# A change to a kernel

A Trainium2 kernel in raw Bass. Each change is traced through the code before it is run; then its result is given, and at the end why.

## The inputs

From the reference program:

~~~python
kernel_name = 'mk_rec_standalone_d1_rec_r8_22fc6d'
~~~

The reference program's inputs, by name, type and shape:

~~~text
r_dense: float32 [2048, 16]
r_sparse: int32 [2048, 32]
L0_rec_tables: float32 [32, 6250, 64]
L0_rec_Wz: float32 [256, 32, 64]
L0_rec_bz: float32 [256]
L0_rec_Wpi: float32 [256, 32, 32]
L0_rec_bpi: float32 [256]
L0_rec_Wpo: float32 [256, 64, 64]
L0_rec_bpo: float32 [256]
L0_rec_B1: float32 [256]
L0_rec_W1: float32 [272, 256]
L0_rec_b1: float32 [256]
L0_rec_W2: float32 [256, 128]
L0_rec_b2: float32 [128]
L0_rec_W3: float32 [128, 1]
L0_rec_b3: float32 [1]
~~~

## The kernel

This version passes the check below.

~~~python
from contextlib import ExitStack
import concourse.bass as bass
from concourse import mybir
ALU = mybir.AluOpType
ACT = mybir.ActivationFunctionType
F32 = mybir.dt.float32
I32 = mybir.dt.int32
AX_X = mybir.AxisListType.X
P = 128
NQ = 4
DMA_INC = 16
def build_rec(nc, sparse_t, dense_t, tables, wz_t, wpi_t, wpo_a, wpo_b, w1, w2, w3,
              bias_cols, b3, ident, field_base, out):
    F, V, E = tables.shape
    B = out.shape[0]
    D1 = w1.shape[1]
    L2 = w2.shape[1]
    DD = w1.shape[0] - D1
    TB = P
    NT = B // TB
    SPC = P // F
    CALLS = TB // SPC
    CQ = CALLS // NQ
    PQ = CQ // 2
    SQ = PQ * SPC
    HALF = TB // 2
    FH = F // 2
    JW = F // 4
    NR = E // 4 + 1
    DH = D1 // P
    assert E == 64 and F == 32 and DH == 2 and L2 == P and NT % 2 == 0
    rows = tables.rearrange("f v e -> (f v) e")
    with ExitStack() as ctx:
        def sb(name, shape, dt=F32):
            return ctx.enter_context(nc.sbuf_tensor(name, shape, dt))
        def pb(name, shape):
            return ctx.enter_context(nc.psum_tensor(name, shape, F32))
        def sem(name):
            return ctx.enter_context(nc.semaphore(name))
        id_sb = sb("id_sb", [P, P])
        base_sb = sb("base_sb", [P, 1], I32)
        wz_sb = sb("wz_sb", [P, FH, D1])
        wpi_sb = sb("wpi_sb", [P, JW, D1])
        wpo_sb = sb("wpo_sb", [P, NR, D1])
        wpo_mirror = sb("wpo_mirror", [P, NR, D1])
        w1_sb = sb("w1_sb", [P, DH, D1])
        w1_dense = sb("w1_dense", [DD, D1])
        w2_sb = sb("w2_sb", [P, DH, L2])
        w3_sb = sb("w3_sb", [P, 1])
        bias_sb = sb("bias_sb", [P, bias_cols.shape[1]])
        b3_sb = sb("b3_sb", [1, 1])
        l1_bias = sb("l1_bias", [P, DH])
        l1_half = sb("l1_half", [P, 2, DH])
        dense_sb = sb("dense_sb", [DD, B])
        y_sb = sb("y_sb", [1, B])
        tanh_warm = sb("tanh_warm", [P, 1])
        raw = sb("raw", [P, NT * CALLS], I32)
        wrap = sb("wrap", [P, NT * CALLS])
        clamped = sb("clamped", [P, NT * CALLS], I32)
        row_no = sb("row_no", [P, 2, CALLS], I32)
        pool_scratch = sb("pool_scratch", [P, 1], I32)
        emb = sb("emb", [P, 2, CALLS, E])
        embT = sb("embT", [P, NQ, PQ * P])
        linT = sb("linT", [P, 2, FH, TB])
        gram = sb("gram", [P, 2, JW, TB])
        s_half = sb("s_half", [P, HALF])
        s_twice = sb("s_twice", [P, TB])
        s_rot = sb("s_rot", [P, NR, TB])
        pairs = sb("pairs", [P, NR, TB])
        l1 = sb("l1", [P, DH, TB])
        h1 = sb("h1", [P, DH, TB])
        h2 = sb("h2", [P, TB])
        s_dram = nc.dram_tensor("s_scratch", [P, TB], F32, kind="Internal").ap()
        ps_t = pb("ps_t", [P, 2, PQ * P])
        ps_g = pb("ps_g", [P, 2, CQ, P])
        ps_a = pb("ps_a", [P, 4, TB])
        ps_b = pb("ps_b", [P, 4, TB])
        ps_l1 = [ps_a[:, 0, :], ps_b[:, 0, :]]
        ps_h1 = [ps_a[:, 1, :], ps_a[:, 2, :]]
        ps_h2 = ps_b[:, 1, :]
        ps_y = ps_b[0:1, 2, :]
        raw_loaded = sem("raw_loaded")
        raw_rest_loaded = sem("raw_rest_loaded")
        base_loaded = sem("base_loaded")
        id_loaded = sem("id_loaded")
        wz_loaded = sem("wz_loaded")
        wpi_loaded = sem("wpi_loaded")
        wpo_loaded = sem("wpo_loaded")
        mlp_loaded = sem("mlp_loaded")
        bias_loaded = sem("bias_loaded")
        rows_step = sem("rows_step")
        bias_step = sem("bias_step")
        wpo_summed = sem("wpo_summed")
        row_no_ready = sem("row_no_ready")
        pool_gate = sem("pool_gate")
        gathered = [[sem(f"gathered{b}{j}") for j in range(NQ)] for b in range(2)]
        transposed = sem("transposed")
        embT_ready = sem("embT_ready")
        lin_ready = sem("lin_ready")
        sum_ready = sem("sum_ready")
        gram_done = sem("gram_done")
        gram_lo_moved = sem("gram_lo_moved")
        gram_hi_moved = sem("gram_hi_moved")
        s_ready = sem("s_ready")
        s_stored = sem("s_stored")
        rot_loaded = sem("rot_loaded")
        pairs_ready = sem("pairs_ready")
        l1_done = sem("l1_done")
        l1_ready = sem("l1_ready")
        layer1_done = sem("layer1_done")
        h1_ready = sem("h1_ready")
        layer2_done = sem("layer2_done")
        h2_ready = sem("h2_ready")
        layer3_done = sem("layer3_done")
        y_ready = sem("y_ready")
        out_stored = sem("out_stored")
        def quarter(t, j):
            return t * NQ + (j + 1)
        block = ctx.enter_context(nc.Block())
        @block.sync
        def _(sp):
            sp.dma_start(raw[:, 0:CALLS], sparse_t[:, 0:CALLS]).then_inc(raw_loaded, DMA_INC)
            sp.dma_start(base_sb[:], field_base).then_inc(base_loaded, DMA_INC)
            sp.dma_start(raw[:, CALLS:], sparse_t[:, CALLS:]).then_inc(raw_rest_loaded, DMA_INC)
            sp.dma_start(id_sb[:], ident).then_inc(id_loaded, DMA_INC)
            sp.dma_start(bias_sb[:], bias_cols).then_inc(bias_loaded, DMA_INC)
            sp.dma_start(wz_sb[:], wz_t).then_inc(wz_loaded, DMA_INC)
            sp.dma_start(wpi_sb[:], wpi_t).then_inc(wpi_loaded, DMA_INC)
            sp.dma_start(wpo_sb[:], wpo_a).then_inc(wpo_loaded, DMA_INC)
            sp.dma_start(wpo_mirror[:], wpo_b).then_inc(wpo_loaded, DMA_INC)
            sp.dma_start(w1_sb[:], w1[0:D1, :].rearrange("(c p) n -> p c n", p=P)).then_inc(mlp_loaded, DMA_INC)
            sp.dma_start(w1_dense[:], w1[D1:, :]).then_inc(mlp_loaded, DMA_INC)
            sp.dma_start(w2_sb[:], w2.rearrange("(c p) n -> p c n", p=P)).then_inc(mlp_loaded, DMA_INC)
            sp.dma_start(w3_sb[:], w3).then_inc(mlp_loaded, DMA_INC)
            sp.dma_start(dense_sb[:], dense_t).then_inc(mlp_loaded, DMA_INC)
            sp.dma_start(b3_sb[:], b3.rearrange("(a n) -> a n", a=1)).then_inc(mlp_loaded, DMA_INC)
            def rotate(t):
                sp.wait_ge(s_ready, t + 1)
                sp.dma_start(s_dram, s_twice[:]).then_inc(s_stored, DMA_INC)
                sp.wait_ge(s_stored, (t + 1) * DMA_INC)
                for h in range(2):
                    n = NR - h
                    src = bass.AP(tensor=s_dram.tensor, offset=h * TB,
                                  ap=[[TB, E], [2 * TB, n], [1, TB]])
                    sp.dma_start(s_rot[h * E:(h + 1) * E, 0:n, :], src).then_inc(rot_loaded, DMA_INC)
            with sp.Fori(0, NT) as t:
                rotate(t)
            sp.wait_ge(y_ready, 1 + NT)
            sp.dma_start(out.rearrange("(a n) -> a n", a=1), y_sb[:]).then_inc(out_stored, DMA_INC)
            sp.wait_ge(out_stored, DMA_INC)
        @block.gpsimd
        def _(pool):
            pool.wait_ge(base_loaded, DMA_INC)
            pool.wait_ge(rows_step, 3)
            def gather(t, parity, first=False):
                if not first:
                    pool.wait_ge(transposed, quarter(t - 2, NQ - 1))
                nc.gpsimd.tensor_tensor(row_no[:, parity, :], clamped[:, bass.ds(t * CALLS, CALLS)],
                                        base_sb[:, 0:1].to_broadcast([P, CALLS]), ALU.add).then_inc(row_no_ready, 1)
                pool.wait_ge(row_no_ready, t + 1)
                nc.gpsimd.tensor_tensor(pool_scratch[:], base_sb[:], base_sb[:], ALU.add).then_inc(pool_gate, 1)
                for c in range(CALLS):
                    nc.gpsimd.indirect_dma_start(
                        out=emb[:, parity, c, :], out_offset=None, in_=rows,
                        in_offset=bass.IndirectOffsetOnAxis(ap=row_no[:, parity, c:c + 1], axis=0),
                    ).then_inc(gathered[parity][c // CQ], DMA_INC)
            gather(0, 0, first=True)
            pool.wait_ge(rows_step, 6)
            gather(1, 1, first=True)
            with pool.Fori(0, NT // 2 - 1) as u:
                gather(u * 2 + 2, 0)
                gather(u * 2 + 3, 1)
        @block.tensor
        def _(pe):
            def transposes(t, parity, use, j):
                pe.wait_ge(gathered[parity][j], use * (CQ * DMA_INC))
                if not (isinstance(t, int) and t == 0 and j < 2):
                    pe.wait_ge(embT_ready, quarter(t, j - 2))
                for k in range(PQ):
                    c = j * CQ + 2 * k
                    mm = nc.tensor.transpose(ps_t[:, j % 2, k * P:(k + 1) * P],
                                             emb[:, parity, c:c + 2, :].rearrange("p c e -> p (c e)"), id_sb[:])
                mm.then_inc(transposed, 1)
            def grams(t, j):
                pe.wait_ge(embT_ready, quarter(t, j))
                if not (isinstance(t, int) and t == 0 and j < 2):
                    pe.wait_ge(gram_lo_moved, quarter(t, j - 2))
                    pe.wait_ge(gram_hi_moved, quarter(t, j - 2))
                for k in range(PQ):
                    for h in range(2):
                        x = embT[h * E:(h + 1) * E, j, k * P:(k + 1) * P]
                        mm = nc.tensor.matmul(ps_g[:, j % 2, h * PQ + k, :], x, x, start=True, stop=True)
                mm.then_inc(gram_done, 1)
            def contract_linear(t, parity):
                pe.wait_ge(lin_ready, quarter(t, NQ - 1))
                for d in range(DH):
                    if d == 1:
                        pe.wait_ge(y_ready, t + 1)
                    for f in range(FH):
                        nc.tensor.matmul(ps_l1[d], wz_sb[:, f, d * P:(d + 1) * P], linT[:, parity, f, :],
                                         start=(f == 0), stop=False)
            def contract_inner(t, parity):
                pe.wait_ge(gram_lo_moved, quarter(t, NQ - 1))
                pe.wait_ge(gram_hi_moved, quarter(t, NQ - 1))
                for d in range(DH):
                    for j in range(JW):
                        nc.tensor.matmul(ps_l1[d], wpi_sb[:, j, d * P:(d + 1) * P], gram[:, parity, j, :],
                                         start=False, stop=False)
            def contract_outer(t, d):
                if d == 0:
                    pe.wait_ge(pairs_ready, t + 1)
                for c in range(NR):
                    k = P if c < NR - 1 else E
                    mm = nc.tensor.matmul(ps_l1[d], wpo_sb[0:k, c, d * P:(d + 1) * P], pairs[0:k, c, :],
                                          start=False, stop=(c == NR - 1))
                if d == DH - 1:
                    mm.then_inc(l1_done, 1)
            def layer1(t):
                pe.wait_ge(l1_ready, t + 1)
                for m in range(DH):
                    for k in range(DH):
                        nc.tensor.matmul(ps_h1[m], w1_sb[:, k, m * P:(m + 1) * P], l1[:, k, :],
                                         start=(k == 0), stop=False)
                    mm = nc.tensor.matmul(ps_h1[m], w1_dense[:, m * P:(m + 1) * P],
                                          dense_sb[:, bass.ds(t * TB, TB)], start=False, stop=True)
                mm.then_inc(layer1_done, 1)
            def layer2(t):
                pe.wait_ge(h1_ready, t + 1)
                for k in range(DH):
                    mm = nc.tensor.matmul(ps_h2, w2_sb[:, k, :], h1[:, k, :], start=(k == 0), stop=(k == DH - 1))
                mm.then_inc(layer2_done, 1)
            def layer3(t):
                pe.wait_ge(h2_ready, t + 1)
                nc.tensor.matmul(ps_y, w3_sb[:], h2[:], start=True, stop=True).then_inc(layer3_done, 1)
            def step(t, parity, use, contract=True):
                prev = t - 1
                transposes(t, parity, use, 0)
                if contract:
                    contract_linear(prev, 1 - parity)
                grams(t, 0)
                transposes(t, parity, use, 1)
                if contract:
                    contract_inner(prev, 1 - parity)
                    contract_outer(prev, 0)
                grams(t, 1)
                transposes(t, parity, use, 2)
                if contract:
                    contract_outer(prev, 1)
                grams(t, 2)
                transposes(t, parity, use, 3)
                if contract:
                    layer1(prev)
                grams(t, 3)
                if contract:
                    layer2(prev)
                    layer3(prev)
            pe.wait_ge(id_loaded, DMA_INC)
            step(0, 0, 1, contract=False)
            pe.wait_ge(wz_loaded, DMA_INC)
            pe.wait_ge(wpi_loaded, DMA_INC)
            pe.wait_ge(wpo_summed, 2)
            pe.wait_ge(mlp_loaded, 6 * DMA_INC)
            with pe.Fori(0, NT // 2 - 1) as u:
                step(u * 2 + 1, 1, u + 1)
                step(u * 2 + 2, 0, u + 2)
            step(NT - 1, 1, NT // 2)
            t = NT - 1
            contract_linear(t, 1)
            contract_inner(t, 1)
            contract_outer(t, 0)
            contract_outer(t, 1)
            layer1(t)
            layer2(t)
            layer3(t)
        def move_gram(copy, parity, j, quadrants):
            for q in quadrants:
                for r in range(4):
                    for_halves = ps_g[q * F:(q + 1) * F, j % 2, :, q * F + r * JW:q * F + (r + 1) * JW]
                    dst = gram[r * F:(r + 1) * F, parity, :, :].rearrange(
                        "p j (h n q) -> p q h n j", h=2, q=SPC)[:, q, :, j * PQ:(j + 1) * PQ, :]
                    last = copy(dst, for_halves.rearrange("p (h n) j -> p h n j", h=2))
            return last
        @block.vector
        def _(dve):
            def clamp_rows(lo, hi, done):
                nc.vector.tensor_scalar(wrap[:, lo:hi], raw[:, lo:hi], 0.0, float(V),
                                        ALU.is_lt, ALU.mult).then_inc(rows_step, 1)
                dve.wait_ge(rows_step, done + 1)
                nc.vector.tensor_tensor(wrap[:, lo:hi], raw[:, lo:hi], wrap[:, lo:hi],
                                        ALU.add).then_inc(rows_step, 1)
                dve.wait_ge(rows_step, done + 2)
                nc.vector.tensor_scalar(clamped[:, lo:hi], wrap[:, lo:hi], 0.0, float(V - 1),
                                        ALU.max, ALU.min).then_inc(rows_step, 1)
            dve.wait_ge(raw_loaded, DMA_INC)
            clamp_rows(0, CALLS, 0)
            dve.wait_ge(raw_rest_loaded, DMA_INC)
            clamp_rows(CALLS, NT * CALLS, 3)
            dve.wait_ge(bias_loaded, DMA_INC)
            nc.vector.tensor_tensor(l1_half[:, 0, :], bias_sb[:, 0:DH], bias_sb[:, DH:2 * DH],
                                    ALU.add).then_inc(bias_step, 1)
            nc.vector.tensor_tensor(l1_half[:, 1, :], bias_sb[:, 2 * DH:3 * DH], bias_sb[:, 3 * DH:4 * DH],
                                    ALU.add).then_inc(bias_step, 1)
            dve.wait_ge(bias_step, 2)
            nc.vector.tensor_tensor(l1_bias[:], l1_half[:, 0, :], l1_half[:, 1, :], ALU.add).then_inc(bias_step, 1)
            def quarter_in(t, parity, j):
                dve.wait_ge(transposed, quarter(t, j))
                if not (isinstance(t, int) and t == 0):
                    dve.wait_ge(lin_ready, quarter(t - 1, j))
                nc.vector.tensor_copy(embT[:, j, :], ps_t[:, j % 2, :]).then_inc(embT_ready, 1)
                dve.wait_ge(embT_ready, quarter(t, j))
                nc.vector.reduce_sum(s_half[:, j * SQ:(j + 1) * SQ],
                                     embT[:, j, :].rearrange("p (s f) -> p s f", f=F), AX_X).then_inc(sum_ready, 1)
            def quarter_gram(t, parity, j):
                dve.wait_ge(gram_done, quarter(t, j))
                move_gram(nc.vector.tensor_copy, parity, j, (0, 1)).then_inc(gram_lo_moved, 1)
            def spread_sums(t):
                dve.wait_ge(sum_ready, quarter(t, NQ - 1))
                for h in range(2):
                    for g in range(2):
                        last = nc.vector.tensor_copy(s_twice[g * E:(g + 1) * E, h * HALF:(h + 1) * HALF],
                                                     s_half[h * E:(h + 1) * E, :])
                last.then_inc(s_ready, 1)
            def form_pairs(t):
                dve.wait_ge(rot_loaded, (t * 2 + 2) * DMA_INC)
                nc.vector.tensor_tensor(pairs[:, 0:NR - 1, :], s_rot[:, 0:NR - 1, :],
                                        s_twice[:].unsqueeze(1).to_broadcast([P, NR - 1, TB]), ALU.mult)
                nc.vector.tensor_tensor(pairs[0:E, NR - 1, :], s_rot[0:E, NR - 1, :], s_twice[0:E, :],
                                        ALU.mult).then_inc(pairs_ready, 1)
            def bias_l1(t):
                dve.wait_ge(l1_done, t + 1)
                for d in range(DH):
                    last = nc.vector.tensor_scalar(l1[:, d, :], ps_l1[d], l1_bias[:, d:d + 1], None, ALU.add)
                last.then_inc(l1_ready, 1)
            def step(t, parity, contract=True):
                prev = t - 1
                quarter_in(t, parity, 0)
                quarter_gram(t, parity, 0)
                quarter_in(t, parity, 1)
                if contract:
                    form_pairs(prev)
                quarter_gram(t, parity, 1)
                quarter_in(t, parity, 2)
                if contract:
                    bias_l1(prev)
                quarter_gram(t, parity, 2)
                quarter_in(t, parity, 3)
                spread_sums(t)
                quarter_gram(t, parity, 3)
            step(0, 0, contract=False)
            dve.wait_ge(wpo_loaded, 2 * DMA_INC)
            nc.vector.tensor_tensor(wpo_sb[0:E, 1:NR - 1, :], wpo_sb[0:E, 1:NR - 1, :],
                                    wpo_mirror[0:E, 1:NR - 1, :], ALU.add).then_inc(wpo_summed, 1)
            nc.vector.tensor_tensor(wpo_sb[E:P, 0:NR - 1, :], wpo_sb[E:P, 0:NR - 1, :],
                                    wpo_mirror[E:P, 0:NR - 1, :], ALU.add).then_inc(wpo_summed, 1)
            dve.wait_ge(bias_step, 3)
            with dve.Fori(0, NT // 2 - 1) as u:
                step(u * 2 + 1, 1)
                step(u * 2 + 2, 0)
            step(NT - 1, 1)
            form_pairs(NT - 1)
            bias_l1(NT - 1)
        @block.scalar
        def _(act):
            b1_col = [bias_sb[:, 4 * DH + m:4 * DH + m + 1] for m in range(DH)]
            b2_col = bias_sb[:, 5 * DH:5 * DH + 1]
            def quarter_linear(t, parity, j):
                act.wait_ge(embT_ready, quarter(t, j))
                for h in range(2):
                    for g in range(2):
                        src = embT[h * E:(h + 1) * E, j, :].rearrange(
                            "p (s g f) -> p g f s", g=2, f=FH)[:, g]
                        s0 = h * HALF + j * SQ
                        last = nc.scalar.copy(linT[g * E:(g + 1) * E, parity, :, s0:s0 + SQ], src)
                last.then_inc(lin_ready, 1)
            def quarter_gram(t, parity, j):
                act.wait_ge(gram_done, quarter(t, j))
                move_gram(nc.scalar.copy, parity, j, (2, 3)).then_inc(gram_hi_moved, 1)
            def tanh1(t):
                act.wait_ge(layer1_done, t + 1)
                for m in range(DH):
                    last = nc.scalar.activation(h1[:, m, :], ps_h1[m], ACT.Tanh, bias=b1_col[m])
                last.then_inc(h1_ready, 1)
            def tanh2(t):
                act.wait_ge(layer2_done, t + 1)
                nc.scalar.activation(h2[:], ps_h2, ACT.Tanh, bias=b2_col).then_inc(h2_ready, 1)
            def store_y(t):
                act.wait_ge(layer3_done, t + 1)
                nc.scalar.activation(y_sb[:, bass.ds(t * TB, TB)], ps_y, ACT.Identity,
                                     bias=b3_sb[:, 0:1]).then_inc(y_ready, 1)
            def step(t, parity, contract=True):
                prev = t - 1
                for j in range(NQ):
                    quarter_linear(t, parity, j)
                    if contract and j == NQ - 1:
                        tanh1(prev)
                    quarter_gram(t, parity, j)
                if contract:
                    tanh2(prev)
                    store_y(prev)
            act.wait_ge(id_loaded, DMA_INC)
            nc.scalar.activation(tanh_warm[:], id_sb[:, 0:1], ACT.Tanh).then_inc(y_ready, 1)
            step(0, 0, contract=False)
            act.wait_ge(bias_loaded, DMA_INC)
            act.wait_ge(mlp_loaded, 6 * DMA_INC)
            with act.Fori(0, NT // 2 - 1) as u:
                step(u * 2 + 1, 1)
                step(u * 2 + 2, 0)
            step(NT - 1, 1)
            tanh1(NT - 1)
            tanh2(NT - 1)
            store_y(NT - 1)
def kernel(r_dense, r_sparse, L0_rec_tables, L0_rec_Wz, L0_rec_bz, L0_rec_Wpi, L0_rec_bpi, L0_rec_Wpo,
           L0_rec_bpo, L0_rec_B1, L0_rec_W1, L0_rec_b1, L0_rec_W2, L0_rec_b2, L0_rec_W3, L0_rec_b3):
    import numpy as np
    import concourse.bacc as bacc
    from concourse import mybir as mb
    from concourse.bass_utils import run_bass_kernel_spmd
    a = {k: np.asarray(v) for k, v in dict(
        dense=r_dense, sparse=r_sparse, tables=L0_rec_tables, wz=L0_rec_Wz, wpi=L0_rec_Wpi, wpo=L0_rec_Wpo,
        w1=L0_rec_W1, w2=L0_rec_W2, w3=L0_rec_W3, bz=L0_rec_bz, bpi=L0_rec_bpi, bpo=L0_rec_bpo,
        B1=L0_rec_B1, b1=L0_rec_b1, b2=L0_rec_b2, b3=L0_rec_b3).items()}
    B, F = a["sparse"].shape
    D1, _, E = a["wz"].shape
    V = a["tables"].shape[1]
    sparse = a["sparse"].reshape(B // P, 2, F // 2, P // F, F).transpose(3, 4, 0, 2, 1).reshape(P, -1)
    wz = a["wz"].reshape(D1, 2, F // 2, E).transpose(1, 3, 2, 0).reshape(P, F // 2, D1)
    wpi = a["wpi"].reshape(D1, F, 4, F // 4).transpose(2, 1, 3, 0).reshape(P, F // 4, D1)
    p = np.arange(E)
    k = np.arange(2)[:, None, None] + 2 * np.arange(E // 4 + 1)[None, None, :]
    q = (p[None, :, None] + k) % E
    pp = np.broadcast_to(p[None, :, None], q.shape)
    wpo_a = a["wpo"][:, pp, q].transpose(1, 2, 3, 0).reshape(P, -1, D1)
    wpo_b = a["wpo"][:, q, pp].transpose(1, 2, 3, 0).reshape(P, -1, D1)
    columns = lambda v: v.reshape(-1, P).T
    bias_cols = np.concatenate([columns(a[n]) for n in ("bz", "bpi", "bpo", "B1", "b1", "b2")], axis=1)
    arrays = {
        "sparse_t": sparse, "dense_t": a["dense"].T, "tables": a["tables"], "wz_t": wz, "wpi_t": wpi,
        "wpo_a": wpo_a, "wpo_b": wpo_b, "w1": a["w1"], "w2": a["w2"], "w3": a["w3"],
        "bias_cols": bias_cols, "b3": a["b3"], "ident": np.eye(P, dtype=np.float32),
        "field_base": (np.arange(P) % F * V).astype(np.int32).reshape(P, 1),
    }
    arrays = {n: np.ascontiguousarray(v) for n, v in arrays.items()}
    nc = bacc.Bacc("TRN2", target_bir_lowering=False, num_devices=1)
    args = [nc.dram_tensor(n, v.shape, mb.dt.from_np(v.dtype), kind="ExternalInput").ap() for n, v in arrays.items()]
    args.append(nc.dram_tensor("out", (B,), F32, kind="ExternalOutput").ap())
    build_rec(nc, *args)
    result = run_bass_kernel_spmd(nc, [arrays], core_ids=[0])
    return result.results[0]["out"]
~~~

## The check

Each version is built for the chip and then run in the instruction-level simulator with its race detector on. The run must end, and the outputs must be finite and agree with the reference within bounds. A version can fail by a data race, a semaphore race, a deadlock, NaN or inf, wrong values, a read of memory that it has not written, or a refusal by the build. The simulator fills memory that was never written with NaN and refuses most reads of bytes that still belong to an earlier tile.

## Change 1, to the kernel above

~~~diff
--- before.py
+++ after.py
@@ -23,7 +23,7 @@
     CQ = CALLS // NQ
     PQ = CQ // 2
     SQ = PQ * SPC
-    HALF = TB // 2
+    SH = TB // 2
     FH = F // 2
     JW = F // 4
     NR = E // 4 + 1
@@ -38,7 +38,7 @@
         def sem(name):
             return ctx.enter_context(nc.semaphore(name))
         id_sb = sb("id_sb", [P, P])
-        base_sb = sb("base_sb", [P, 1], I32)
+        base_sb = sb("base_sb", [P, 1])
         wz_sb = sb("wz_sb", [P, FH, D1])
         wpi_sb = sb("wpi_sb", [P, JW, D1])
         wpo_sb = sb("wpo_sb", [P, NR, D1])
@@ -55,15 +55,17 @@
         y_sb = sb("y_sb", [1, B])
         tanh_warm = sb("tanh_warm", [P, 1])
         raw = sb("raw", [P, NT * CALLS], I32)
-        wrap = sb("wrap", [P, NT * CALLS])
-        clamped = sb("clamped", [P, NT * CALLS], I32)
+        bounded = sb("bounded", [P, NT * CALLS])
+        from_end = sb("from_end", [P, NT * CALLS])
+        rows_all = sb("rows_all", [P, NT * CALLS], I32)
         row_no = sb("row_no", [P, 2, CALLS], I32)
-        pool_scratch = sb("pool_scratch", [P, 1], I32)
+        pool_gate_in = sb("pool_gate_in", [P, 1], I32)
+        pool_gate_out = sb("pool_gate_out", [P, 1], I32)
         emb = sb("emb", [P, 2, CALLS, E])
         embT = sb("embT", [P, NQ, PQ * P])
         linT = sb("linT", [P, 2, FH, TB])
         gram = sb("gram", [P, 2, JW, TB])
-        s_half = sb("s_half", [P, HALF])
+        s_half = sb("s_half", [P, NQ, SQ])
         s_twice = sb("s_twice", [P, TB])
         s_rot = sb("s_rot", [P, NR, TB])
         pairs = sb("pairs", [P, NR, TB])
@@ -92,7 +94,7 @@
         bias_step = sem("bias_step")
         wpo_summed = sem("wpo_summed")
         row_no_ready = sem("row_no_ready")
-        pool_gate = sem("pool_gate")
+        gate_cleared = sem("gate_cleared")
         gathered = [[sem(f"gathered{b}{j}") for j in range(NQ)] for b in range(2)]
         transposed = sem("transposed")
         embT_ready = sem("embT_ready")
@@ -116,6 +118,14 @@
         out_stored = sem("out_stored")
         def quarter(t, j):
             return t * NQ + (j + 1)
+        LAST = NT - 1
+        part_2a, part_2b = [(LAST - 1 + h, LAST - 1, 0, h * SH, SH) for h in range(2)]
+        part_1a, part_1b = [(LAST + 1 + h, LAST, 1, h * SH, SH) for h in range(2)]
+        def whole(t, parity):
+            return (t, t, parity, 0, TB)
+        def arrived(part):
+            _, t, _, c0, ns = part
+            return quarter(t, (c0 + ns) * NQ // TB - 1)
         block = ctx.enter_context(nc.Block())
         @block.sync
         def _(sp):
@@ -134,42 +144,45 @@
             sp.dma_start(w3_sb[:], w3).then_inc(mlp_loaded, DMA_INC)
             sp.dma_start(dense_sb[:], dense_t).then_inc(mlp_loaded, DMA_INC)
             sp.dma_start(b3_sb[:], b3.rearrange("(a n) -> a n", a=1)).then_inc(mlp_loaded, DMA_INC)
-            def rotate(t):
-                sp.wait_ge(s_ready, t + 1)
-                sp.dma_start(s_dram, s_twice[:]).then_inc(s_stored, DMA_INC)
-                sp.wait_ge(s_stored, (t + 1) * DMA_INC)
+            def rotate(part):
+                n, _, _, c0, ns = part
+                cols = slice(c0, c0 + ns)
+                sp.wait_ge(s_ready, n + 1)
+                sp.dma_start(s_dram[:, cols], s_twice[:, cols]).then_inc(s_stored, DMA_INC)
+                sp.wait_ge(s_stored, (n + 1) * DMA_INC)
                 for h in range(2):
-                    n = NR - h
-                    src = bass.AP(tensor=s_dram.tensor, offset=h * TB,
-                                  ap=[[TB, E], [2 * TB, n], [1, TB]])
-                    sp.dma_start(s_rot[h * E:(h + 1) * E, 0:n, :], src).then_inc(rot_loaded, DMA_INC)
-            with sp.Fori(0, NT) as t:
-                rotate(t)
+                    chunks = NR - h
+                    src = bass.AP(tensor=s_dram.tensor, offset=h * TB + c0,
+                                  ap=[[TB, E], [2 * TB, chunks], [1, ns]])
+                    sp.dma_start(s_rot[h * E:(h + 1) * E, 0:chunks, cols], src).then_inc(rot_loaded, DMA_INC)
+            with sp.Fori(0, LAST - 1) as t:
+                rotate(whole(t, None))
+            for part in (part_2a, part_2b, part_1a, part_1b):
+                rotate(part)
             sp.wait_ge(y_ready, 1 + NT)
             sp.dma_start(out.rearrange("(a n) -> a n", a=1), y_sb[:]).then_inc(out_stored, DMA_INC)
             sp.wait_ge(out_stored, DMA_INC)
         @block.gpsimd
         def _(pool):
-            pool.wait_ge(base_loaded, DMA_INC)
-            pool.wait_ge(rows_step, 3)
-            def gather(t, parity, first=False):
-                if not first:
-                    pool.wait_ge(transposed, quarter(t - 2, NQ - 1))
-                nc.gpsimd.tensor_tensor(row_no[:, parity, :], clamped[:, bass.ds(t * CALLS, CALLS)],
-                                        base_sb[:, 0:1].to_broadcast([P, CALLS]), ALU.add).then_inc(row_no_ready, 1)
-                pool.wait_ge(row_no_ready, t + 1)
-                nc.gpsimd.tensor_tensor(pool_scratch[:], base_sb[:], base_sb[:], ALU.add).then_inc(pool_gate, 1)
+            def gather(parity):
                 for c in range(CALLS):
                     nc.gpsimd.indirect_dma_start(
                         out=emb[:, parity, c, :], out_offset=None, in_=rows,
                         in_offset=bass.IndirectOffsetOnAxis(ap=row_no[:, parity, c:c + 1], axis=0),
                     ).then_inc(gathered[parity][c // CQ], DMA_INC)
-            gather(0, 0, first=True)
-            pool.wait_ge(rows_step, 6)
-            gather(1, 1, first=True)
+            def gather_next(t, parity):
+                pool.wait_ge(row_no_ready, t + 1)
+                nc.gpsimd.tensor_tensor(pool_gate_out[:], pool_gate_in[:], pool_gate_in[:],
+                                        ALU.add).then_inc(gate_cleared, 1)
+                gather(parity)
+            nc.gpsimd.memset(pool_gate_in[:], 0)
+            pool.wait_ge(row_no_ready, 1)
+            gather(0)
+            pool.wait_ge(row_no_ready, 2)
+            gather(1)
             with pool.Fori(0, NT // 2 - 1) as u:
-                gather(u * 2 + 2, 0)
-                gather(u * 2 + 3, 1)
+                gather_next(u * 2 + 2, 0)
+                gather_next(u * 2 + 3, 1)
         @block.tensor
         def _(pe):
             def transposes(t, parity, use, j):
@@ -191,110 +204,162 @@
                         x = embT[h * E:(h + 1) * E, j, k * P:(k + 1) * P]
                         mm = nc.tensor.matmul(ps_g[:, j % 2, h * PQ + k, :], x, x, start=True, stop=True)
                 mm.then_inc(gram_done, 1)
-            def contract_linear(t, parity):
-                pe.wait_ge(lin_ready, quarter(t, NQ - 1))
+            def contract_linear(part):
+                n, t, parity, c0, ns = part
+                cols = slice(c0, c0 + ns)
+                pe.wait_ge(lin_ready, arrived(part))
                 for d in range(DH):
-                    if d == 1:
+                    if d == 1 and c0 == 0:
                         pe.wait_ge(y_ready, t + 1)
                     for f in range(FH):
-                        nc.tensor.matmul(ps_l1[d], wz_sb[:, f, d * P:(d + 1) * P], linT[:, parity, f, :],
-                                         start=(f == 0), stop=False)
-            def contract_inner(t, parity):
-                pe.wait_ge(gram_lo_moved, quarter(t, NQ - 1))
-                pe.wait_ge(gram_hi_moved, quarter(t, NQ - 1))
+                        nc.tensor.matmul(ps_l1[d][:, cols], wz_sb[:, f, d * P:(d + 1) * P],
+                                         linT[:, parity, f, cols], start=(f == 0), stop=False)
+            def contract_inner(part):
+                n, t, parity, c0, ns = part
+                cols = slice(c0, c0 + ns)
+                pe.wait_ge(gram_lo_moved, arrived(part))
+                pe.wait_ge(gram_hi_moved, arrived(part))
                 for d in range(DH):
                     for j in range(JW):
-                        nc.tensor.matmul(ps_l1[d], wpi_sb[:, j, d * P:(d + 1) * P], gram[:, parity, j, :],
-                                         start=False, stop=False)
-            def contract_outer(t, d):
+                        nc.tensor.matmul(ps_l1[d][:, cols], wpi_sb[:, j, d * P:(d + 1) * P],
+                                         gram[:, parity, j, cols], start=False, stop=False)
+            def contract_outer(part, d):
+                n, t, parity, c0, ns = part
+                cols = slice(c0, c0 + ns)
                 if d == 0:
-                    pe.wait_ge(pairs_ready, t + 1)
+                    pe.wait_ge(pairs_ready, n + 1)
                 for c in range(NR):
                     k = P if c < NR - 1 else E
-                    mm = nc.tensor.matmul(ps_l1[d], wpo_sb[0:k, c, d * P:(d + 1) * P], pairs[0:k, c, :],
-                                          start=False, stop=(c == NR - 1))
-                if d == DH - 1:
+                    mm = nc.tensor.matmul(ps_l1[d][:, cols], wpo_sb[0:k, c, d * P:(d + 1) * P],
+                                          pairs[0:k, c, cols], start=False, stop=(c == NR - 1))
+                if d == DH - 1 and c0 + ns == TB:
                     mm.then_inc(l1_done, 1)
             def layer1(t):
                 pe.wait_ge(l1_ready, t + 1)
                 for m in range(DH):
+                    nc.tensor.matmul(ps_h1[m], w1_dense[:, m * P:(m + 1) * P],
+                                     dense_sb[:, bass.ds(t * TB, TB)], start=True, stop=False)
                     for k in range(DH):
-                        nc.tensor.matmul(ps_h1[m], w1_sb[:, k, m * P:(m + 1) * P], l1[:, k, :],
-                                         start=(k == 0), stop=False)
-                    mm = nc.tensor.matmul(ps_h1[m], w1_dense[:, m * P:(m + 1) * P],
-                                          dense_sb[:, bass.ds(t * TB, TB)], start=False, stop=True)
+                        mm = nc.tensor.matmul(ps_h1[m], w1_sb[:, k, m * P:(m + 1) * P], l1[:, k, :],
+                                              start=False, stop=(k == DH - 1))
                 mm.then_inc(layer1_done, 1)
             def layer2(t):
                 pe.wait_ge(h1_ready, t + 1)
                 for k in range(DH):
-                    mm = nc.tensor.matmul(ps_h2, w2_sb[:, k, :], h1[:, k, :], start=(k == 0), stop=(k == DH - 1))
+                    mm = nc.tensor.matmul(ps_h2, w2_sb[:, k, :], h1[:, k, :],
+                                          start=(k == 0), stop=(k == DH - 1))
                 mm.then_inc(layer2_done, 1)
             def layer3(t):
                 pe.wait_ge(h2_ready, t + 1)
                 nc.tensor.matmul(ps_y, w3_sb[:], h2[:], start=True, stop=True).then_inc(layer3_done, 1)
-            def step(t, parity, use, contract=True):
-                prev = t - 1
+            def step(t, parity, use, part):
+                contract_linear(part)
                 transposes(t, parity, use, 0)
-                if contract:
-                    contract_linear(prev, 1 - parity)
+                contract_inner(part)
                 grams(t, 0)
+                contract_outer(part, 0)
                 transposes(t, parity, use, 1)
-                if contract:
-                    contract_inner(prev, 1 - parity)
-                    contract_outer(prev, 0)
+                contract_outer(part, 1)
                 grams(t, 1)
                 transposes(t, parity, use, 2)
-                if contract:
-                    contract_outer(prev, 1)
+                layer1(t - 1)
                 grams(t, 2)
+                layer2(t - 1)
                 transposes(t, parity, use, 3)
-                if contract:
-                    layer1(prev)
+                layer3(t - 1)
                 grams(t, 3)
-                if contract:
-                    layer2(prev)
-                    layer3(prev)
             pe.wait_ge(id_loaded, DMA_INC)
-            step(0, 0, 1, contract=False)
+            for j in range(NQ):
+                transposes(0, 0, 1, j)
+                grams(0, j)
             pe.wait_ge(wz_loaded, DMA_INC)
             pe.wait_ge(wpi_loaded, DMA_INC)
             pe.wait_ge(wpo_summed, 2)
             pe.wait_ge(mlp_loaded, 6 * DMA_INC)
-            with pe.Fori(0, NT // 2 - 1) as u:
-                step(u * 2 + 1, 1, u + 1)
-                step(u * 2 + 2, 0, u + 2)
-            step(NT - 1, 1, NT // 2)
-            t = NT - 1
-            contract_linear(t, 1)
-            contract_inner(t, 1)
-            contract_outer(t, 0)
-            contract_outer(t, 1)
+            with pe.Fori(0, NT // 2 - 2) as u:
+                step(u * 2 + 1, 1, u + 1, whole(u * 2, 0))
+                step(u * 2 + 2, 0, u + 2, whole(u * 2 + 1, 1))
+            step(LAST - 2, 1, NT // 2 - 1, whole(LAST - 3, 0))
+            t, parity, use, part = LAST - 1, 0, NT // 2, whole(LAST - 2, 1)
+            contract_linear(part)
+            transposes(t, parity, use, 0)
+            contract_inner(part)
+            grams(t, 0)
+            contract_outer(part, 0)
+            transposes(t, parity, use, 1)
+            contract_outer(part, 1)
+            grams(t, 1)
+            transposes(t, parity, use, 2)
+            layer1(t - 1)
+            grams(t, 2)
+            layer2(t - 1)
+            transposes(t, parity, use, 3)
+            layer3(t - 1)
+            grams(t, 3)
+            contract_linear(part_2a)
+            contract_inner(part_2a)
+            contract_outer(part_2a, 0)
+            contract_outer(part_2a, 1)
+            t, parity = LAST, 1
+            transposes(t, parity, use, 0)
+            contract_linear(part_2b)
+            contract_inner(part_2b)
+            grams(t, 0)
+            contract_outer(part_2b, 0)
+            transposes(t, parity, use, 1)
+            contract_outer(part_2b, 1)
+            grams(t, 1)
+            layer1(t - 1)
+            transposes(t, parity, use, 2)
+            layer2(t - 1)
+            grams(t, 2)
+            layer3(t - 1)
+            contract_linear(part_1a)
+            contract_inner(part_1a)
+            transposes(t, parity, use, 3)
+            contract_outer(part_1a, 0)
+            grams(t, 3)
+            contract_outer(part_1a, 1)
+            contract_linear(part_1b)
+            contract_inner(part_1b)
+            contract_outer(part_1b, 0)
+            contract_outer(part_1b, 1)
             layer1(t)
             layer2(t)
             layer3(t)
         def move_gram(copy, parity, j, quadrants):
             for q in quadrants:
                 for r in range(4):
-                    for_halves = ps_g[q * F:(q + 1) * F, j % 2, :, q * F + r * JW:q * F + (r + 1) * JW]
-                    dst = gram[r * F:(r + 1) * F, parity, :, :].rearrange(
-                        "p j (h n q) -> p q h n j", h=2, q=SPC)[:, q, :, j * PQ:(j + 1) * PQ, :]
-                    last = copy(dst, for_halves.rearrange("p (h n) j -> p h n j", h=2))
+                    src = ps_g[q * F:(q + 1) * F, j % 2, :, q * F + r * JW:q * F + (r + 1) * JW]
+                    dst = gram[r * F:(r + 1) * F, parity, :, 2 * j * SQ:2 * (j + 1) * SQ].rearrange(
+                        "p j (m q) -> p q m j", q=SPC)[:, q]
+                    last = copy(dst, src)
             return last
         @block.vector
         def _(dve):
-            def clamp_rows(lo, hi, done):
-                nc.vector.tensor_scalar(wrap[:, lo:hi], raw[:, lo:hi], 0.0, float(V),
+            def bound_rows(lo, hi, done):
+                nc.vector.tensor_scalar(bounded[:, lo:hi], raw[:, lo:hi], float(-V), float(V - 1),
+                                        ALU.max, ALU.min).then_inc(rows_step, 1)
+                dve.wait_ge(rows_step, done + 1)
+                nc.vector.tensor_scalar(from_end[:, lo:hi], bounded[:, lo:hi], 0.0, float(V),
                                         ALU.is_lt, ALU.mult).then_inc(rows_step, 1)
-                dve.wait_ge(rows_step, done + 1)
-                nc.vector.tensor_tensor(wrap[:, lo:hi], raw[:, lo:hi], wrap[:, lo:hi],
-                                        ALU.add).then_inc(rows_step, 1)
                 dve.wait_ge(rows_step, done + 2)
-                nc.vector.tensor_scalar(clamped[:, lo:hi], wrap[:, lo:hi], 0.0, float(V - 1),
-                                        ALU.max, ALU.min).then_inc(rows_step, 1)
+            def number_rows(dst, lo, hi):
+                return nc.vector.scalar_tensor_tensor(
+                    out=dst, in0=bounded[:, lo:hi], scalar=base_sb[:, 0:1], in1=from_end[:, lo:hi],
+                    op0=ALU.add, op1=ALU.add)
+            def next_rows(t, parity):
+                nc.vector.tensor_copy(row_no[:, parity, :],
+                                      rows_all[:, bass.ds(t * CALLS, CALLS)]).then_inc(row_no_ready, 1)
             dve.wait_ge(raw_loaded, DMA_INC)
-            clamp_rows(0, CALLS, 0)
+            bound_rows(0, CALLS, 0)
+            dve.wait_ge(base_loaded, DMA_INC)
+            number_rows(row_no[:, 0, :], 0, CALLS).then_inc(row_no_ready, 1)
             dve.wait_ge(raw_rest_loaded, DMA_INC)
-            clamp_rows(CALLS, NT * CALLS, 3)
+            bound_rows(CALLS, NT * CALLS, 2)
+            number_rows(row_no[:, 1, :], CALLS, 2 * CALLS).then_inc(row_no_ready, 1)
+            number_rows(rows_all[:, CALLS:], CALLS, NT * CALLS).then_inc(rows_step, 1)
+            dve.wait_ge(rows_step, 5)
             dve.wait_ge(bias_loaded, DMA_INC)
             nc.vector.tensor_tensor(l1_half[:, 0, :], bias_sb[:, 0:DH], bias_sb[:, DH:2 * DH],
                                     ALU.add).then_inc(bias_step, 1)
@@ -302,63 +367,99 @@
                                     ALU.add).then_inc(bias_step, 1)
             dve.wait_ge(bias_step, 2)
             nc.vector.tensor_tensor(l1_bias[:], l1_half[:, 0, :], l1_half[:, 1, :], ALU.add).then_inc(bias_step, 1)
-            def quarter_in(t, parity, j):
+            def quarter_in(t, j):
                 dve.wait_ge(transposed, quarter(t, j))
                 if not (isinstance(t, int) and t == 0):
                     dve.wait_ge(lin_ready, quarter(t - 1, j))
                 nc.vector.tensor_copy(embT[:, j, :], ps_t[:, j % 2, :]).then_inc(embT_ready, 1)
                 dve.wait_ge(embT_ready, quarter(t, j))
-                nc.vector.reduce_sum(s_half[:, j * SQ:(j + 1) * SQ],
-                                     embT[:, j, :].rearrange("p (s f) -> p s f", f=F), AX_X).then_inc(sum_ready, 1)
+                nc.vector.reduce_sum(s_half[:, j, :], embT[:, j, :].rearrange("p (s f) -> p s f", f=F),
+                                     AX_X).then_inc(sum_ready, 1)
             def quarter_gram(t, parity, j):
                 dve.wait_ge(gram_done, quarter(t, j))
                 move_gram(nc.vector.tensor_copy, parity, j, (0, 1)).then_inc(gram_lo_moved, 1)
-            def spread_sums(t):
-                dve.wait_ge(sum_ready, quarter(t, NQ - 1))
+            def spread_sums(part):
+                n, t, parity, c0, ns = part
+                dve.wait_ge(sum_ready, arrived(part))
+                j0, j1 = c0 // (2 * SQ), (c0 + ns) // (2 * SQ)
                 for h in range(2):
                     for g in range(2):
-                        last = nc.vector.tensor_copy(s_twice[g * E:(g + 1) * E, h * HALF:(h + 1) * HALF],
-                                                     s_half[h * E:(h + 1) * E, :])
+                        dst = s_twice[g * E:(g + 1) * E, :].rearrange("p (j h s) -> p h j s", h=2, s=SQ)
+                        last = nc.vector.tensor_copy(dst[:, h, j0:j1, :], s_half[h * E:(h + 1) * E, j0:j1, :])
                 last.then_inc(s_ready, 1)
-            def form_pairs(t):
-                dve.wait_ge(rot_loaded, (t * 2 + 2) * DMA_INC)
-                nc.vector.tensor_tensor(pairs[:, 0:NR - 1, :], s_rot[:, 0:NR - 1, :],
-                                        s_twice[:].unsqueeze(1).to_broadcast([P, NR - 1, TB]), ALU.mult)
-                nc.vector.tensor_tensor(pairs[0:E, NR - 1, :], s_rot[0:E, NR - 1, :], s_twice[0:E, :],
+            def form_pairs(part):
+                n, t, parity, c0, ns = part
+                cols = slice(c0, c0 + ns)
+                dve.wait_ge(rot_loaded, (n * 2 + 2) * DMA_INC)
+                nc.vector.tensor_tensor(pairs[:, 0:NR - 1, cols], s_rot[:, 0:NR - 1, cols],
+                                        s_twice[:, cols].unsqueeze(1).to_broadcast([P, NR - 1, ns]), ALU.mult)
+                nc.vector.tensor_tensor(pairs[0:E, NR - 1, cols], s_rot[0:E, NR - 1, cols], s_twice[0:E, cols],
                                         ALU.mult).then_inc(pairs_ready, 1)
             def bias_l1(t):
                 dve.wait_ge(l1_done, t + 1)
                 for d in range(DH):
                     last = nc.vector.tensor_scalar(l1[:, d, :], ps_l1[d], l1_bias[:, d:d + 1], None, ALU.add)
                 last.then_inc(l1_ready, 1)
-            def step(t, parity, contract=True):
-                prev = t - 1
-                quarter_in(t, parity, 0)
+            def step(t, parity, part, rows_for=None):
+                form_pairs(part)
+                quarter_in(t, 0)
                 quarter_gram(t, parity, 0)
-                quarter_in(t, parity, 1)
-                if contract:
-                    form_pairs(prev)
+                quarter_in(t, 1)
+                bias_l1(t - 1)
                 quarter_gram(t, parity, 1)
-                quarter_in(t, parity, 2)
-                if contract:
-                    bias_l1(prev)
+                quarter_in(t, 2)
                 quarter_gram(t, parity, 2)
-                quarter_in(t, parity, 3)
-                spread_sums(t)
+                quarter_in(t, 3)
+                spread_sums(whole(t, parity))
+                if rows_for is not None:
+                    next_rows(rows_for, parity)
                 quarter_gram(t, parity, 3)
-            step(0, 0, contract=False)
+            for j in range(NQ):
+                quarter_in(0, j)
+                if j == NQ - 1:
+                    spread_sums(whole(0, 0))
+                    next_rows(2, 0)
+                quarter_gram(0, 0, j)
             dve.wait_ge(wpo_loaded, 2 * DMA_INC)
             nc.vector.tensor_tensor(wpo_sb[0:E, 1:NR - 1, :], wpo_sb[0:E, 1:NR - 1, :],
                                     wpo_mirror[0:E, 1:NR - 1, :], ALU.add).then_inc(wpo_summed, 1)
             nc.vector.tensor_tensor(wpo_sb[E:P, 0:NR - 1, :], wpo_sb[E:P, 0:NR - 1, :],
                                     wpo_mirror[E:P, 0:NR - 1, :], ALU.add).then_inc(wpo_summed, 1)
             dve.wait_ge(bias_step, 3)
-            with dve.Fori(0, NT // 2 - 1) as u:
-                step(u * 2 + 1, 1)
-                step(u * 2 + 2, 0)
-            step(NT - 1, 1)
-            form_pairs(NT - 1)
-            bias_l1(NT - 1)
+            with dve.Fori(0, NT // 2 - 2) as u:
+                step(u * 2 + 1, 1, whole(u * 2, 0), u * 2 + 3)
+                step(u * 2 + 2, 0, whole(u * 2 + 1, 1), u * 2 + 4)
+            step(LAST - 2, 1, whole(LAST - 3, 0), LAST)
+            t, parity = LAST - 1, 0
+            form_pairs(whole(LAST - 2, 1))
+            quarter_in(t, 0)
+            quarter_gram(t, parity, 0)
+            quarter_in(t, 1)
+            spread_sums(part_2a)
+            bias_l1(t - 1)
+            quarter_gram(t, parity, 1)
+            quarter_in(t, 2)
+            quarter_gram(t, parity, 2)
+            form_pairs(part_2a)
+            quarter_in(t, 3)
+            spread_sums(part_2b)
+            quarter_gram(t, parity, 3)
+            t, parity = LAST, 1
+            quarter_in(t, 0)
+            form_pairs(part_2b)
+            quarter_gram(t, parity, 0)
+            quarter_in(t, 1)
+            spread_sums(part_1a)
+            quarter_gram(t, parity, 1)
+            bias_l1(t - 1)
+            quarter_in(t, 2)
+            quarter_gram(t, parity, 2)
+            form_pairs(part_1a)
+            quarter_in(t, 3)
+            spread_sums(part_1b)
+            quarter_gram(t, parity, 3)
+            form_pairs(part_1b)
+            bias_l1(t)
         @block.scalar
         def _(act):
             b1_col = [bias_sb[:, 4 * DH + m:4 * DH + m + 1] for m in range(DH)]
@@ -369,8 +470,8 @@
                     for g in range(2):
                         src = embT[h * E:(h + 1) * E, j, :].rearrange(
                             "p (s g f) -> p g f s", g=2, f=FH)[:, g]
-                        s0 = h * HALF + j * SQ
-                        last = nc.scalar.copy(linT[g * E:(g + 1) * E, parity, :, s0:s0 + SQ], src)
+                        c0 = (2 * j + h) * SQ
+                        last = nc.scalar.copy(linT[g * E:(g + 1) * E, parity, :, c0:c0 + SQ], src)
                 last.then_inc(lin_ready, 1)
             def quarter_gram(t, parity, j):
                 act.wait_ge(gram_done, quarter(t, j))
@@ -387,28 +488,45 @@
                 act.wait_ge(layer3_done, t + 1)
                 nc.scalar.activation(y_sb[:, bass.ds(t * TB, TB)], ps_y, ACT.Identity,
                                      bias=b3_sb[:, 0:1]).then_inc(y_ready, 1)
-            def step(t, parity, contract=True):
-                prev = t - 1
-                for j in range(NQ):
-                    quarter_linear(t, parity, j)
-                    if contract and j == NQ - 1:
-                        tanh1(prev)
-                    quarter_gram(t, parity, j)
-                if contract:
-                    tanh2(prev)
-                    store_y(prev)
+            def step(t, parity):
+                quarter_linear(t, parity, 0)
+                quarter_gram(t, parity, 0)
+                quarter_linear(t, parity, 1)
+                quarter_gram(t, parity, 1)
+                quarter_linear(t, parity, 2)
+                tanh1(t - 1)
+                quarter_gram(t, parity, 2)
+                tanh2(t - 1)
+                quarter_linear(t, parity, 3)
+                store_y(t - 1)
+                quarter_gram(t, parity, 3)
             act.wait_ge(id_loaded, DMA_INC)
             nc.scalar.activation(tanh_warm[:], id_sb[:, 0:1], ACT.Tanh).then_inc(y_ready, 1)
-            step(0, 0, contract=False)
+            for j in range(NQ):
+                quarter_linear(0, 0, j)
+                quarter_gram(0, 0, j)
             act.wait_ge(bias_loaded, DMA_INC)
             act.wait_ge(mlp_loaded, 6 * DMA_INC)
-            with act.Fori(0, NT // 2 - 1) as u:
+            with act.Fori(0, NT // 2 - 2) as u:
                 step(u * 2 + 1, 1)
                 step(u * 2 + 2, 0)
-            step(NT - 1, 1)
-            tanh1(NT - 1)
-            tanh2(NT - 1)
-            store_y(NT - 1)
+            step(LAST - 2, 1)
+            step(LAST - 1, 0)
+            t, parity = LAST, 1
+            quarter_linear(t, parity, 0)
+            quarter_gram(t, parity, 0)
+            quarter_linear(t, parity, 1)
+            quarter_gram(t, parity, 1)
+            tanh1(t - 1)
+            quarter_linear(t, parity, 2)
+            tanh2(t - 1)
+            quarter_gram(t, parity, 2)
+            store_y(t - 1)
+            quarter_linear(t, parity, 3)
+            quarter_gram(t, parity, 3)
+            tanh1(t)
+            tanh2(t)
+            store_y(t)
 def kernel(r_dense, r_sparse, L0_rec_tables, L0_rec_Wz, L0_rec_bz, L0_rec_Wpi, L0_rec_bpi, L0_rec_Wpo,
            L0_rec_bpo, L0_rec_B1, L0_rec_W1, L0_rec_b1, L0_rec_W2, L0_rec_b2, L0_rec_W3, L0_rec_b3):
     import numpy as np
@@ -422,7 +540,8 @@
     B, F = a["sparse"].shape
     D1, _, E = a["wz"].shape
     V = a["tables"].shape[1]
-    sparse = a["sparse"].reshape(B // P, 2, F // 2, P // F, F).transpose(3, 4, 0, 2, 1).reshape(P, -1)
+    sparse = a["sparse"].reshape(B // P, NQ, 2, F // 2 // NQ, P // F, F)
+    sparse = sparse.transpose(4, 5, 0, 1, 3, 2).reshape(P, -1)
     wz = a["wz"].reshape(D1, 2, F // 2, E).transpose(1, 3, 2, 0).reshape(P, F // 2, D1)
     wpi = a["wpi"].reshape(D1, F, 4, F // 4).transpose(2, 1, 3, 0).reshape(P, F // 4, D1)
     p = np.arange(E)
@@ -437,7 +556,7 @@
         "sparse_t": sparse, "dense_t": a["dense"].T, "tables": a["tables"], "wz_t": wz, "wpi_t": wpi,
         "wpo_a": wpo_a, "wpo_b": wpo_b, "w1": a["w1"], "w2": a["w2"], "w3": a["w3"],
         "bias_cols": bias_cols, "b3": a["b3"], "ident": np.eye(P, dtype=np.float32),
-        "field_base": (np.arange(P) % F * V).astype(np.int32).reshape(P, 1),
+        "field_base": (np.arange(P) % F * V).astype(np.float32).reshape(P, 1),
     }
     arrays = {n: np.ascontiguousarray(v) for n, v in arrays.items()}
     nc = bacc.Bacc("TRN2", target_bir_lowering=False, num_devices=1)
~~~

### Trace

1. The diff, in order.
 - `SH` replaces `HALF`. `base_sb` becomes fp32. `bounded`, `from_end` and `rows_all` replace `wrap` and `clamped`. `pool_gate_in` and `pool_gate_out` are new. `s_half` becomes [P, 4, 16].
 - Tuples `whole`, `part_2a/2b/1a/1b` and `arrived` describe work by columns.
 - SP: `rotate(part)` works on columns of `s_dram` and `s_rot`.
 - Pool: row numbers are no longer computed here, and the `transposed` wait is gone.
 - PE: contractions take column ranges, layer 1 starts with dense, and the order is new, with a hand-written tail.
 - DVE: row numbers, `next_rows`, new order and tail.
 - `move_gram`, `linT`, the `spread_sums` copies and the host `sparse` take a new sample order.
 - ACT: new order.

2. Sizes: SPC=4, CALLS=32, CQ=8, PQ=4, SQ=16. `ps_t` takes 2 banks, `ps_g` 4, and `ps_a` and `ps_b` one each, 8 in all, unchanged. SBUF grows by about 128·NT bytes, and the large buffers sum to roughly 130 KiB of 208 KiB.

3. Does the sample order agree everywhere? Call c = 8j+2k+h puts sample q at `embT` half h, column 128k+32q+f. `linT` uses c0=(2j+h)·16 plus 4k+q. `move_gram` writes 32j+4m+q with m=4h+k. `spread_sums` uses "(j h s)". The host reshapes to (NT, j4, h2, k4, q4, F) and transposes to (q, f, NT, j, k, h), so call 8j+2k+h holds sample 32j+16h+4k+q. All four agree. Both `move_gram` operands are [32, 8, 8].

4. Row numbers. Raw is clamped to [-V, V-1], and V is added where negative, which equals the old result. `rows_step` reaches 1,2 then 3,4 then 5, and the waits are 1, 2, 3, 4, 5. `scalar_tensor_tensor` has fp32 inputs in SBUF from partition 0 and an fp32 pointer scalar, which is legal on DVE. The sum is fp32 where the old Pool add was integer, so it is exact only below 2^24, or V under 524288. The printed shape of `L0_rec_tables` gives V = 6250, so the sum is exact.

5. Who protects `row_no` and `emb` with `pool.wait_ge(transposed, ...)` gone? `next_rows(2, 0)` follows `quarter_in(0, 3)`, which waits `transposed` ≥ 4; PE reached that after full `gathered[0][*]`. So the DMAs have read `row_no[:,0]` and PE has read `emb`. Then `row_no_ready` becomes 3, and `gather_next(2,0)` waits 3. In a middle step, step 1 prepares tile 3 (value 4). At the end, step LAST-3 (or the preamble if NT=4) prepares LAST-1, and step LAST-2 prepares LAST. Every tile is prepared once, in order. `gathered` is never incremented for the next use before PE has passed the previous one.

6. `memset(pool_gate_in)` has no increment, and the gate `tensor_tensor` reads it. Are they ordered? Both cover the same partitions on Pool, and the Trainium skill's GPSIMD page puts the stale read only where a different core wrote; here each core reads its own share. Between them also lie 64 indirect DMAs on the same queue, whose completions lead through PE and DVE to `row_no_ready` 3. Whether the detector accepts a Pool read-after-write on that chain is the one point left slightly open. `gate_cleared` has no waiter.

7. PSUM written bits. The Trainium skill's PSUM page says `first_mm` clears the bits, not the data, over the whole bank and written quadrants. Bank A holds `ps_l1[0]` and both `ps_h1`; bank B holds `ps_l1[1]`, `ps_h2` and `ps_y`. In each step linear, inner and outer finish before `layer1`, `layer2` and `layer3` start. In the tail, 2a finishes outer d=1 before 2b starts; 2b finishes before `layer1(LAST-1)`; 1a starts after `layer3(LAST-1)` and finishes before 1b. No open group loses its bits, and finished columns keep their data. Layer 1 with dense first has start on the first matmul and stop on the last.

8. PSUM bank conflicts. `bias_l1` reads A and B while PE touches only `ps_t` and `ps_g`, until `l1_ready`. `tanh1` reads A until `layer2` has waited `h1_ready`; `tanh2` reads B until `layer3` has waited. `store_y` reads B, and d=1 waits `y_ready` t+1 when c0=0. Part 2b skips it: is there a later read of `ps_y`? No `layer3` lies between 2a and 2b, so 2a's wait for LAST covers it. Part 1a waits LAST+1, the warm-up plus stores 0..LAST-1. DVE and ACT reads of `ps_g` stay in different quadrants.

9. Counts of parts. Whole tiles 0..LAST-2 give n+1 = 1..LAST-1; then 2a, 2b, 1a, 1b give LAST, LAST+1, LAST+2, LAST+3. `s_ready`, `s_stored` and `pairs_ready` follow, and `rot_loaded` follows with 2 DMAs each. `l1_done` rises only where c0+ns==TB, once per tile.

10. Can loads of part n+1 fill `rot_loaded` for part n? DVE order is spread 2a, pairs 2a, spread 2b, pairs 2b, spread 1a, pairs 1a, spread 1b, pairs 1b. Each spread follows the full wait for the previous loads, so no increments mix. That alternation, with the `embT_ready` wait of the `quarter_in` between, also protects `s_twice`, `s_dram` and `s_rot`. The read AP reaches row 63+32=95 and, for h=1, 64+30=94, in bounds.

11. Is `pairs` overwritten too early, now that `form_pairs` opens the step? `bias_l1(t-2)` in the step before waited `l1_done` for that tile, so `contract_outer` had read it. In the tail, 2a follows `bias_l1(LAST-2)` and 1a follows `bias_l1(LAST-1)`; 2b and 1b touch the other half under the same waits. `arrived` is quarter 1 for the a parts: `linT`, `gram` and `s_half` columns 0:64 come from j=0,1. Parity buffers are rewritten only after `transposed` or `gram_done` counts later than the PE reads.

12. Deadlock, middle step. PE linear needs `lin_ready(t-1,3)` and `store_y(t-2)`, both from the previous step. Outer 0 needs pairs, formed first by DVE. `bias_l1` on DVE needs outer 1, before `grams(t,1)`. `layer1` needs it; `tanh1` follows `quarter_linear(t,2)`, fed by transposes 2 before `layer1`; `tanh2` follows gram 2, before `layer2` is awaited by `layer3`. No cycle.

13. Deadlock, tail. Outer 2b needs pairs 2b, after `quarter_in(LAST,0)`, whose transposes precede. `layer1(LAST-1)` needs `bias_l1` after gram 1, already issued. `layer2` needs `tanh1` after ACT gram 1. `layer3` needs `tanh2` after `quarter_linear 2`. 1a needs `store_y` after ACT gram 2, issued before `layer3`. Outer 1a 0 needs pairs 1a after gram 2. `grams(t,3)` needs `quarter_in 3`, whose transposes precede. All are satisfied. `use` stays NT//2 for LAST, the right count for `gathered[1]`.

14. Weighing: no certain fault was found. The riskiest accesses are the unsignalled `memset` of `pool_gate_in`, covered by the same-core order and the chain through `row_no_ready`, and the half-tile restarts in bank A and B, closed by part 2a finishing before 2b starts. A pass is forecast, with a detector report on the gate operand as the main remaining risk.

Verdict before the run: it passes the check (chance of passing: 83 in 100).

### Result

The version failed with a data race.

~~~text
RaceCondition: Single-core race (core 0)
READ(pool_gate_in) without proper synchronization with prior op WRITE(pool_gate_in) which is Pool instruction #5, but this READ is only synchronized with Pool instructions through #4.
Prior Instruction I-108 :  PL Memset out=[dt.int32@pool_gate_in_set:[[1, 128], [1, 1]]] mode=Const constant=0 
Current Instruction I-313 :  PL TensorTensor wait:S[row_no_ready]>=R[Pool_tmp_310] out=[dt.int32@pool_gate_out_set:[[1, 128], [1, 1]]] in=[dt.int32@pool_gate_in_set:[[1, 128], [1, 1]], dt.int32@pool_gate_in_set:[[1, 128], [1, 1]]] op=AluOpType.add  update:S[gate_cleared]++1
~~~

## Trying a fix

The message names the Pool `memset` of `pool_gate_in` (I-108, Pool instruction #5) and the gate `tensor_tensor` in `gather_next` (I-313) that reads it, synchronized only through #4. Step 6 saw the missing increment but took queue order and the gather chain for an ordering. The `memset` signals nothing, and the `row_no_ready` wait counts increments by DVE, so no wait covers its completion. The change set this off by adding `nc.gpsimd.memset(pool_gate_in[:], 0)` without an increment. A repair can signal the `memset` and make Pool wait for it. The same slip likely stands at `pool_gate_out`: each gate rewrites it, and `gate_cleared` has no waiter, whereas the old Pool-produced `row_no_ready` covered `pool_scratch`. A counted wait inside `gather_next` mends both.

~~~diff
--- before.py
+++ after.py
@@ -172,9 +172,10 @@
                     ).then_inc(gathered[parity][c // CQ], DMA_INC)
             def gather_next(t, parity):
+                pool.wait_ge(gate_cleared, t - 1)
                 pool.wait_ge(row_no_ready, t + 1)
                 nc.gpsimd.tensor_tensor(pool_gate_out[:], pool_gate_in[:], pool_gate_in[:],
                                         ALU.add).then_inc(gate_cleared, 1)
                 gather(parity)
-            nc.gpsimd.memset(pool_gate_in[:], 0)
+            nc.gpsimd.memset(pool_gate_in[:], 0).then_inc(gate_cleared, 1)
             pool.wait_ge(row_no_ready, 1)
             gather(0)
~~~

The `memset` brings `gate_cleared` to 1, which tile 2 awaits; its gate brings 2, which tile 3 awaits, and so on. Every counted increment precedes its wait on Pool, and the next follows it, so neither deadlock nor a semaphore race arises. No buffer is added. The remaining risk is a second fault, in the reordered loop or tail, that the run stopped before reaching; the counts traced there hold, so a pass is likelier. Chance of passing: 86 in 100.

The patched version passed the check.

The run confirms that `gate_cleared` closes the reported race and that its counts neither deadlock nor race; it was not run on a chip. The patch cures the fault. The order it adds for `pool_gate_out` was not tested alone, so that need is not proven. For the `memset` alone, one wait before the loop should do.

## Why change 1 failed

The rule that decides the case is that a Pool read after a Pool write of the same bytes needs a wait that the write's completion reaches, or an explicit drain. It comes from the message: the indirect DMAs issued in between, and the chain from their completions to `row_no_ready`, did not count.

Before the change the gate read `base_sb`, loaded by DMA and awaited.

Only the checker objects: nothing reads `pool_gate_out`, so a stale gate input cannot reach `out`. That follows from the code.

The trace in hindsight. Step 6 went wrong. It found the exact pair and all but closed it, leaving only the detector's view slightly open, on two assumptions. The first was that reading one's own core's partitions satisfies the race detector; the Trainium skill's GPSIMD engine reference speaks there of stale bytes on the chip, and the detector still asked for a wait. The second was that DMAs issued after the memset prove that it completed. Their completion increments `gathered`, and no increment hangs on the memset. Of the 64 DMAs that the step counts, only the 32 of `gather(0)` lead to `row_no_ready` 3, since `next_rows(2, 0)` waits for nothing of tile 1. Step 14 rests on the same two assumptions. The missing increment, which the step itself noted, showed the gap before the run. That `gate_cleared` has no waiter was not the sign, since `pool_gate` had none in the passing kernel.

The same step also passed over the repeated writes of `pool_gate_out`. In the failing version they rest on `row_no_ready` raised by DVE, which waits for no earlier gate directly; the patched version orders them, but no run shows whether the check would have refused them. Step 12 drops one link: `tanh2` waits for `layer2`, and `layer3` waits for `tanh2`; its finding of no cycle does not depend on that. The counts in steps 2, 4, 5, 9 and 10 hold on a recount.

To carry over. When a change adds a Pool write, or moves a semaphore's producer from Pool to another engine, check each Pool read or rewrite of bytes that an earlier Pool instruction wrote for a wait that its completion reaches, or an explicit drain. DMAs issued later on the same queue did not count for this checker.
